# A change to a kernel

A Trainium2 kernel in Tile. Each change is traced through the code before it is run; then its result is given, and at the end why.

## The inputs

The reference program's inputs, by name, type and shape:

~~~text
x: float32 [6250, 128]
src: int32 [206250]
dst: int32 [206250]
edge_attr_48: float32 [206250, 48]
L0_gnn_w_self: float32 [128, 128]
L0_gnn_w_neigh: float32 [128, 128]
L0_gnn_b_neigh: float32 [128]
L1_gnn_Wl: float32 [128, 128]
L1_gnn_bl: float32 [128]
L1_gnn_Wr: float32 [128, 128]
L1_gnn_gn_weight: float32 [128]
L1_gnn_gn_bias: float32 [128]
L1_gnn_mean_scale: float32 [128]
L2_gnn_W: float32 [3, 128, 128]
L2_gnn_att_src: float32 [3, 4, 32]
L2_gnn_att_dst: float32 [3, 4, 32]
L2_gnn_bias: float32 [3, 128]
L3_gnn_u: float32 [64, 16]
L3_gnn_W1: float32 [288, 256]
L3_gnn_b1: float32 [256]
L3_gnn_W2: float32 [256, 128]
L3_gnn_b2: float32 [128]
~~~

## The kernel

This version passes the check below. Parts that the changes do not touch are left out, as marked.

~~~python
from contextlib import ExitStack
import numpy as np
import concourse.bass as bass
import concourse.tile as tile
from concourse import mybir
F32 = mybir.dt.float32
F16 = mybir.dt.float16
BF16 = mybir.dt.bfloat16
F8 = mybir.dt.float8e4
I32 = mybir.dt.int32
I8 = mybir.dt.int8
AF = mybir.ActivationFunctionType
OP = mybir.AluOpType
AX = mybir.AxisListType
PSUM = bass.MemoryType.PSUM
DRAM = bass.MemoryType.DRAM
N = 6250
E = 206250
D = 128
P = 128
NB = 49
NP = NB * P
LAST = N - (NB - 1) * P
NG = NP // 2
NT = 25
SR = 12891
BIGD = 8191
HS = 4096.0
EPS = 1e-5
CH = 512
NCH = 13
BT = 16
DE = 48
# ... lines 34 to 40 stand in the diff
NCHK = 32
RB = [(40, 9), (0, 8), (8, 8), (16, 8), (24, 8), (32, 8)]
LOS = 2048.0
AHEAD = 3.0
LATE = 6
ESR = 16.0
TR = 8192
BIG = 3.3e38
def widths(total, step):
    out = []
    o = 0
    while o < total:
        out.append((o, min(step, total - o)))
        o += step
    return out
class K:
    pass
class Load:
    def __init__(self):
        self.p = self.d = self.a = 0.0
    def step(self, p):
        self.p = max(self.p + p, self.d, self.a)
        self.d = max(self.d, self.p - AHEAD)
        self.a = max(self.a, self.p - AHEAD)
    def add(self, d=0.0, a=0.0):
        self.d += d
        self.a += a
    def pick(self, d, a):
        if self.a + a <= self.d + d:
            self.a += a
            return True
        self.d += d
        return False
def build(ctx, tc, a, out, dbg=None):
    nc = tc.nc
    k = K()
    k.nc, k.tc, k.a, k.out, k.dbg = nc, tc, a, out, dbg or {}
    k.const = ctx.enter_context(tc.tile_pool(name="const", bufs=1))
    k.dram = ctx.enter_context(tc.tile_pool(name="dram", bufs=1, space=DRAM))
    constants(k)
    nc_state(k)
    with ExitStack() as s:
        phase_a(k, s)
    with ExitStack() as s:
        gat(k, s)
    general(k)
    return k
def nc_state(k):
    c = k.const
    k.es = [c.tile([P, NH, NB], F32, name=f"es{i}") for i in range(2)]
    k.ed = [c.tile([P, NH, NB], F32, name=f"ed{i}") for i in range(2)]
    k.mh = [c.tile([P, NCHK, NH], F32, name=f"mh{i}") for i in range(2)]
    k.hd = [k.dram.tile([P, NH, NB, 33], F32, name=f"hd{i}") for i in range(3)]
    k.edr = [k.dram.tile([NH * NB, P], F32, name=f"edr{i}") for i in range(3)]
    k.he = k.dram.tile([2, P, NP], F32, name="he")
    k.x2d = k.dram.tile([P, NB, D], F32, name="x2d")
def constants(k):
    nc, c = k.nc, k.const
    k.identf = c.tile([P, P], F32, name="identf")
    with tc_pool(k, "cj", 1) as p:
        jp = p.tile([P, P], I32, name="jp")
        nc.gpsimd.iota(jp, pattern=[[1, P]], base=0, channel_multiplier=-1)
        nc.vector.tensor_scalar(k.identf, jp, 0.0, None, op0=OP.is_equal)
    k.ident16 = c.tile([P, P], F16, name="ident16")
    nc.vector.tensor_copy(k.ident16, k.identf)
    k.negid16 = c.tile([P, P], F16, name="negid16")
    nc.vector.tensor_scalar(k.negid16, k.identf, -1.0, None, op0=OP.mult)
    k.onesf = c.tile([P, P], F32, name="onesf")
    nc.gpsimd.memset(k.onesf, 1.0)
    k.mhalf = c.tile([P, 8], F32, name="mhalf")
    nc.gpsimd.memset(k.mhalf, -0.5)
    def weight(name, shape):
        t = c.tile(shape, F32, name="w_" + name)
        nc.sync.dma_start(t, k.a[name])
        return t
    def row(name, n):
        t = c.tile([P, n], F32, name="r_" + name)
        src = k.a[name]
        nc.sync.dma_start(t, bass.AP(tensor=src.tensor, offset=src.offset, ap=[[0, P], [1, n]]))
        return t
    k.w_self = weight("w_self", [P, P])
    k.w_neigh = weight("w_neigh", [P, P])
    k.wlT = weight("wlT", [P, P])
    k.wrT = weight("wrT", [P, P])
    k.b_neigh = row("b_neigh", P)
    k.bl = row("bl", P)
# ... lines 127 to 141 left out
    with ExitStack() as s:
        q = s.enter_context(tc_pool(k, "cq", 1))
        ps = s.enter_context(tc_pool(k, "cps", 1, space=PSUM))
# ... lines 145 to 148 left out
        up = ps.tile([P, 2], F32, name="up")
# ... lines 150 to 152 left out
        for i in range(3):
# ... lines 154 to 160 left out
            wp = ps.tile([P, 2 * NH], F32, name="wp")
# ... lines 162 to 182 left out
def phase_a(k, s):
    nc, tc, a = k.nc, k.tc, k.a
    k.keep = s.enter_context(tc.tile_pool(name="keep", bufs=1))
    keep = k.keep
    xx = k.xx = keep.tile([P, NB, D], F32, name="xx")
    h1 = k.h1 = keep.tile([P, NB, 2, D], F16, name="h1")
    base1 = k.base1 = keep.tile([P, NB, D], F32, name="base1")
    xv = a["x"].rearrange("(b p) f -> p b f", p=P)
    for o, w in widths(NB, 13):
        nc.sync.dma_start(xx[:, o:o + w, :], xv[:, o:o + w, :])
# ... lines 193 to 196 left out
    with ExitStack() as sa:
        wa = sa.enter_context(tc.tile_pool(name="wa", bufs=1))
        h0 = wa.tile([P, NB, 2, D], F16, name="h0")
# ... lines 200 to 205 left out
        with ExitStack() as sp:
            prep_l0(k, sp, h0)
        build_a(k, sa, keysT, h0)
    with ExitStack() as sb:
        phase_b(k, sb)
def prep_edges(k, s, keysT):
# ... lines 212 to 214 left out
    ps = s.enter_context(tc.tile_pool(name="peps", bufs=2, space=PSUM))
# ... lines 216 to 228 left out
    cps = ps.tile([P, NT, 9], F32, name="cps")
# ... lines 230 to 252 left out
    for o, w in widths(NT, 5):
        win = q2.tile([P, 5, 2, P], I32, name="win")
        for i in range(w):
            nc.gpsimd.indirect_dma_start(
                out=win[:, i, :, :].rearrange("p a b -> p (a b)"), out_offset=None, in_=a["windows"],
                in_offset=bass.IndirectOffsetOnAxis(ap=r0i[:, o + i:o + i + 1], axis=0))
        sh = [P, w, P]
        dl = q2.tile([P, 5, P], F32, name="dl")[:, :w]
        nc.vector.tensor_tensor(dl, win[:, :w, 0, :], g2[:, o:o + w, None].to_broadcast(sh), op=OP.subtract)
        for j in range(3):
            lj = q2.tile([P, 5, P], F16, name="lj")[:, :w]
            nc.vector.tensor_scalar(lj, dl, float(j), None, op0=OP.is_lt)
            nc.vector.tensor_reduce(cn[:, o:o + w, j], lj, axis=AX.X, op=OP.add)
        nc.vector.tensor_scalar(dl, dl, -1.0, 2.0, op0=OP.max, op1=OP.min)
        inv = q2.tile([P, 5, P], F32, name="inv")[:, :w]
        nc.vector.scalar_tensor_tensor(inv, dl, -1.0, dl, op0=OP.add, op1=OP.mult)
        nc.vector.scalar_tensor_tensor(dl, inv, 128.0, dl, op0=OP.mult, op1=OP.add)
        si = q2.tile([P, 5, P], I32, name="si")[:, :w]
        nc.vector.tensor_scalar(si, win[:, :w, 1, :], 7, None, op0=OP.logical_shift_right)
        rk = q2.tile([P, 5, P], F16, name="rk")[:, :w]
        nc.vector.scalar_tensor_tensor(rk, si, 2.0, dl, op0=OP.mult, op1=OP.add)
        si2 = q2.tile([P, 5, P], I32, name="si2")[:, :w]
        nc.vector.tensor_scalar(si2, win[:, :w, 1, :], 127, None, op0=OP.bitwise_and)
        sp = q2.tile([P, 5, P], F16, name="sp")[:, :w]
        nc.vector.tensor_copy(sp, si2)
        for i in range(w):
            tp = ps.tile([P, 2, P], F16, name="tp")
            nc.tensor.transpose(tp[:, 0, :], rk[:, i, :], k.ident16)
            nc.tensor.transpose(tp[:, 1, :], sp[:, i, :], k.ident16)
            nc.scalar.copy(keysT[:, o + i, :, :], tp)
    st = q.tile([P, 2, 2, NT], F32, name="st")
    for j in range(2):
        nc.vector.tensor_tensor(st[:, j, 0, :], cn[:, :, j + 1], cn[:, :, j], op=OP.subtract)
        nc.vector.scalar_tensor_tensor(st[:, j, 1, :], r0, 16.0, cn[:, :, j + 1], op0=OP.mult, op1=OP.add)
    jq = q.tile([P, 64, 2], F32, name="jq")
    nc.gpsimd.iota(jq, pattern=[[-1, 64], [0, 2]], base=0, channel_multiplier=1, allow_small_or_imprecise_dtypes=True)
    sel = q.tile([P, 2, 2, P], F32, name="sel")
    nc.gpsimd.memset(sel, 0.0)
    for u in range(2):
        for j in range(2):
            nc.vector.tensor_scalar(sel[:, u, j, :].rearrange("p (q j) -> p q j", j=2)[:, :, j:j + 1],
                                    jq[:, :, j:j + 1], float(64 * u), None, op0=OP.is_equal)
    nd = ps.tile([P, 2, 2, NT], F32, name="nd")
    for u in range(2):
        for j in range(2):
            nc.tensor.matmul(nd[:, u, :, :], sel[:, u, j, :], st[:, j, :, :], start=(u == 0 and j == 0), stop=(j == 1),
                             skip_group_check=True)
    deg = k.const.tile([P, 50], F32, name="deg")
    end = k.const.tile([P, 50], F32, name="end")
    for u in range(2):
        nc.vector.tensor_copy(deg.rearrange("p (t u) -> p t u", u=2)[:, :, u], nd[:, u, 0, :])
        nc.vector.tensor_copy(end.rearrange("p (t u) -> p t u", u=2)[:, :, u], nd[:, u, 1, :])
    k.deg, k.end = deg, end
    nc.vector.tensor_scalar(k.rdeg, deg[:, :NB], 1.0, None, op0=OP.max)
    nc.vector.reciprocal(k.rdeg, k.rdeg)
    k.rdegs = k.const.tile([P, NB], F32, name="rdegs")
    nc.vector.tensor_scalar(k.rdegs, k.rdeg, 1.0 / HS, None, op0=OP.mult)
    bad = k.bad = k.const.tile([P, 8], F32, name="bad")
    nc.vector.memset(bad, 0.0)
    f1 = q.tile([P, NT], F32, name="f1")
    f2 = q.tile([P, NT], F32, name="f2")
    nc.vector.tensor_scalar(f1, cn[:, :, 2], 127.5, None, op0=OP.is_gt)
    nc.vector.tensor_scalar(f2, cn[:, :, 0], 0.5, None, op0=OP.is_lt)
    nc.vector.scalar_tensor_tensor(f2, r0, 0.5, f2, op0=OP.is_gt, op1=OP.mult)
    nc.vector.tensor_tensor(f1, f1, f2, op=OP.max)
    nc.vector.memset(f1[64:, NT - 1:], 0.0)
    nc.vector.tensor_reduce(bad[:, 0:1], f1, axis=AX.X, op=OP.max)
    f3 = q.tile([P, 50], F32, name="f3")
    nc.vector.tensor_scalar(f3, deg, float(HALO), None, op0=OP.is_gt)
    nc.vector.tensor_reduce(bad[:, 6:7], f3, axis=AX.X, op=OP.max)
def split(k, pool, hs, hl, n):
    nc = k.nc
    nc.scalar.copy(hl[:, :, 0, :], hs)
    nc.vector.tensor_tensor(hl[:, :, 1, :], hs, hl[:, :, 0, :], op=OP.subtract)
def prep_l0(k, s, h0):
    nc, tc = k.nc, k.tc
    q = s.enter_context(tc.tile_pool(name="pl", bufs=2))
    ps = s.enter_context(tc.tile_pool(name="plps", bufs=2, space=PSUM))
    for o, w in widths(NB, 4):
        hs = q.tile([P, 4, D], F32, name="hs")
        def write(b, rs, nb):
            nc.scalar.activation(hs[:, b, :], k.xx[:, o + b, :], AF.Relu, bias=nb, scale=rs)
        layer_norm(k, q, k.xx[:, o:o + w, :], w, HS, write)
        split(k, q, hs[:, :w, :], h0[:, o:o + w, :, :], w)
        self_term(k, q, ps, hs, w, k.w_self, k.b_neigh, k.xx[:, o:o + w, :], k.xx[:, o:o + w, :])
def self_term(k, q, ps, hs, w, wt, bias, add, dst):
    nc = k.nc
    tp = ps.tile([P, 4, P], F32, name="tps")
    for b in range(w):
        nc.tensor.transpose(tp[:, b, :], hs[:, b, :], k.identf)
    hT = q.tile([P, 4, P], F32, name="hT")
    nc.scalar.mul(hT[:, :w, :], tp[:, :w, :], 1.0 / HS)
    mp = ps.tile([P, 4, P], F32, name="mps")
    for b in range(w):
        nc.tensor.matmul(mp[:, b, :], hT[:, b, :], wt, start=True, stop=True)
    if add is None:
        nc.vector.tensor_tensor(dst, mp[:, :w, :], bias[:, None, :].to_broadcast([P, w, P]), op=OP.add)
    else:
        nc.gpsimd.tensor_tensor(add, add, bias[:, None, :].to_broadcast([P, w, P]), op=OP.add)
        nc.vector.tensor_tensor(dst, mp[:, :w, :], add, op=OP.add)
def aggregate(k, ag, a_t, h, o, b0, w):
    nc = k.nc
    cols = slice(b0 * P, (b0 + w) * P)
    for sb in range(NB):
        for i in range(2):
            nc.tensor.matmul(ag[:, cols], h[:, sb, i, :], a_t[:, sb, cols], start=(sb == 0 and i == 0), stop=False,
                             skip_group_check=True)
            if (2 * sb + i) * w % 4 == 0:
                yield
    for b in range(b0, b0 + w):
        for i in range(2):
            nc.tensor.matmul(ag[:, b * P:(b + 1) * P], h[:, o + b, i, :], k.negid16, start=False,
                             stop=(b == b0 + w - 1 and i == 1), skip_group_check=True)
    yield
class Work:
    def __init__(self):
        self.q = []
    def add(self, steps):
        self.q.append(steps)
    def run(self, n=None):
        while self.q and n != 0:
            if next(self.q[0], self) is self:
                self.q.pop(0)
            else:
                n = None if n is None else n - 1
def run(steps, n=None):
    while steps is not None and n != 0:
        if next(steps, steps) is steps:
            return
        n = None if n is None else n - 1
def build_a(k, s, keysT, h0):
    nc, tc = k.nc, k.tc
    c1 = s.enter_context(tc.tile_pool(name="ba1", bufs=1, side="right"))
    ap = s.enter_context(tc.tile_pool(name="baA", bufs=2))
    oh = s.enter_context(tc.tile_pool(name="baO", bufs=2, side="right"))
    q = s.enter_context(tc.tile_pool(name="baQ", bufs=1))
    pm = s.enter_context(tc.tile_pool(name="baM", bufs=2, space=PSUM))
    pg = s.enter_context(tc.tile_pool(name="baG", bufs=2, space=PSUM))
    pp = s.enter_context(tc.tile_pool(name="baP", bufs=1, space=PSUM))
    io = c1.tile([P, P, BT], F16, name="io")
    nc.gpsimd.iota(io, pattern=[[1, P], [0, BT]], base=0, channel_multiplier=0, allow_small_or_imprecise_dtypes=True)
    def onehots(c, at, wb, work, each, ready=None):
        for u in range(wb * 4):
            t, g0 = divmod(c * 256 + u * BT, P)
            L = oh.tile([P, P, BT], F16, name="L")
            R = oh.tile([P, 98, BT], F16, name="R")
            nc.vector.tensor_tensor(R, io[:, :98, :], keysT[:, t, 0, None, g0:g0 + BT].to_broadcast([P, 98, BT]),
                                    op=OP.is_equal)
            nc.vector.tensor_tensor(L, io, keysT[:, t, 1, None, g0:g0 + BT].to_broadcast([P, P, BT]),
                                    op=OP.is_equal)
            for v in range(2):
                M = pm.tile([P, 8, P], F32, name="M")
                for g in range(8):
                    nc.tensor.matmul(M[:, g, :98], L[:, :, v * 8 + g], R[:, :, v * 8 + g], start=True, stop=True,
                                     skip_group_check=True)
                col = u * 32 + v * 16
                nc.scalar.activation(at[:, :, col:col + 16].rearrange("p s (g j) -> p s g j", j=2),
                                     M[:, :, :98].rearrange("p g (s j) -> p s g j", j=2), AF.Copy, saturate=True)
                work.run(each)
            if u % 4 == 3:
                b = u // 4
                blk = at[:, 4 * c + b, b * P:(b + 1) * P]
                nc.vector.tensor_tensor(blk, blk, k.ident16, op=OP.add, saturate=False)
                if ready:
                    ready(b)
        r, h = (c // 2, c % 2) if c < 12 else (5, 2)
        nc.sync.dma_start(k.adram[r][:, :, h * CH:h * CH + wb * P].rearrange("s p w -> p s w"), at[:, :, :wb * P])
        if "A" in k.dbg:
            nc.sync.dma_start(k.dbg["A"][:, :, c * CH:c * CH + wb * P].rearrange("s p w -> p s w"), at[:, :, :wb * P])
    def finish(o, ag, wb):
        agT = q.tile([P, CH], F32, name="agT")
        nc.scalar.copy(agT[:, :wb * P], ag[:, :wb * P])
        mp = pp.tile([P, 4, P], F32, name="mps")
        for b in range(wb):
            nc.tensor.matmul(mp[:, b, :], agT[:, b * P:(b + 1) * P], k.w_neigh, start=True, stop=True)
        yield
        for b in range(wb):
            nc.vector.scalar_tensor_tensor(k.xx[:, o + b, :], mp[:, b, :], k.rdegs[:, o + b:o + b + 1],
                                           k.xx[:, o + b, :], op0=OP.mult, op1=OP.add)
        yield
        hs = q.tile([P, 4, D], F32, name="hs")
        def write(b, rs, nb):
            nc.scalar.activation(hs[:, b, :], k.xx[:, o + b, :], AF.Relu, bias=nb, scale=rs)
        layer_norm(k, q, k.xx[:, o:o + wb, :], wb, HS, write)
        if "x1" in k.dbg:
            nc.sync.dma_start(k.dbg["x1"][:, o:o + wb, :], k.xx[:, o:o + wb, :])
        yield
        split(k, q, hs[:, :wb, :], k.h1[:, o:o + wb, :, :], wb)
        yield
        self_term(k, q, pp, hs, wb, k.wrT, k.bl, None, k.base1[:, o:o + wb, :])
        nc.vector.scalar_tensor_tensor(k.xx[:, o:o + wb, :], hs[:, :wb, :], 1.0 / HS, k.xx[:, o:o + wb, :],
                                       op0=OP.mult, op1=OP.add)
    work = Work()
    order = [NCH - 1] + list(range(NCH - 1))
    for n, c in enumerate(order):
        wb = min(4, NB - 4 * c)
        at = ap.tile([P, NB, CH], F8, name="at")
        ag = [pg.tile([P, CH], F32, name="ag") for _ in range(2)]
        last = n >= NCH - SPLIT
        groups = [(0, 3), (3, 1)] if last else [(0, 2), (2, 2)] if wb == 4 else [(0, 1)]
        def ready(b):
            for g, (o, w) in enumerate(groups):
                if o <= b < o + w and (last or b == o + w - 1):
                    b0, bw = (b, 1) if last else (o, w)
                    work.add(aggregate(k, ag[g], at, h0, 4 * c, b0, bw))
                    if b == o + w - 1:
                        work.add(finish(4 * c + o, ag[g][:, o * P:], w))
        onehots(c, at, wb, work, 4, ready)
    work.run()
def edge_scans(k, s):
    nc, a = k.nc, k.a
    q1 = s.enter_context(tc_pool(k, "es1", 1, side="right"))
    q3 = s.enter_context(tc_pool(k, "es3", 3, side="right"))
    q2 = s.enter_context(tc_pool(k, "es2", 2, side="right"))
    k.esum = k.dram.tile([P, EP, DE], F32, name="esum")
    k.emax = k.dram.tile([P, EP, DE], F32, name="emax")
    pieces = [(o - HALO, w) for o, w in widths(HALO + EP, PIECE)]
    assert pieces[1][0] == 0
    W = PIECE + 1
    fs = q1.tile([P, len(pieces), W], BF16, name="fs")
    fx = q1.tile([P, len(pieces), W], BF16, name="fx")
    src = a["edge_attr"]
    def load(i):
        o, n = pieces[i]
        mx = q3.tile([P, W, DE], F32, name="mx")
        nc.gpsimd.dma_start(mx[:, 1:n + 1, :].rearrange("p n f -> p (n f)"),
                            bass.AP(tensor=src.tensor, offset=src.offset + (o + HALO) * DE,
                                    ap=[[EP * DE, P], [1, n * DE]]))
        return mx
    def flags():
        n1 = HALO + EP + 1
        seq = q2.tile([P, W, DE], F32, name="sm").rearrange("p n f -> p (n f)")[:, :n1].bitcast(I32)
        nc.sync.dma_start(seq, a["dseq"])
        lt = q2.tile([P, W, DE], F32, name="sm").rearrange("p n f -> p (n f)")[:, :n1 - 1]
        nc.vector.tensor_tensor(lt, seq[:, 1:], seq[:, :-1], op=OP.is_lt)
        nc.vector.tensor_reduce(k.bad[:, 1:2], lt, axis=AX.X, op=OP.max)
        nc.vector.memset(fs, 0.0)
        m = (len(pieces) - 1) * PIECE
        nc.vector.tensor_tensor(fs[:, :len(pieces) - 1, 1:], seq[:, 1:m + 1].rearrange("p (i n) -> p i n", n=PIECE),
                                seq[:, :m].rearrange("p (i n) -> p i n", n=PIECE), op=OP.is_equal)
        n = pieces[-1][1]
        nc.vector.tensor_tensor(fs[:, len(pieces) - 1, 1:n + 1], seq[:, m + 1:m + n + 1], seq[:, m:m + n], op=OP.is_equal)
        nc.vector.tensor_scalar(fx, fs, 2.0, -1.0, op0=OP.mult, op1=OP.add)
        nc.vector.tensor_scalar(fx, fx, BIG, None, op0=OP.mult)
    nxt = load(0)
    flags()
    yield
    psm = pmx = None
    for i, (o, n) in enumerate(pieces):
        mx = nxt
        if i + 1 < len(pieces):
            nxt = load(i + 1)
        sm = q2.tile([P, W, DE], F32, name="sm")
        for t, prev, c0, f, op0, op1 in ((sm, psm, 0.0, fs, OP.mult, OP.add), (mx, pmx, -BIG, fx, OP.min, OP.max)):
            if prev is None:
                nc.vector.memset(mx[:, 0, :], c0)
            else:
                nc.vector.tensor_copy(mx[:, 0, :], prev)
            for c in range(DE):
                nc.vector.tensor_tensor_scan(t[:, :n + 1, c], f[:, i, :n + 1], mx[:, :n + 1, c], c0, op0=op0, op1=op1)
                if c % 4 == 3:
                    yield
            if o >= 0:
                nc.gpsimd.dma_start((k.esum if t is sm else k.emax)[:, o:o + n, :], t[:, 1:n + 1, :])
        psm, pmx = sm[:, n, :], mx[:, n, :]
        yield
def tc_pool(k, name, bufs, **kw):
    return k.tc.tile_pool(name=name, bufs=bufs, **kw)
def phase_b(k, s):
    pp = s.enter_context(tc_pool(k, "bP", 2, space=PSUM))
    p1 = s.enter_context(tc_pool(k, "bS", 1, space=PSUM))
    sums = p1.tile([P, 4, P], F32, name="sums")
    sqs = p1.tile([P, 4, P], F32, name="sqs")
    qs = s.enter_context(tc_pool(k, "bsh", 1))
    k.shift = qs.tile([P, P], F32, name="shift")
    scans = edge_scans(k, s)
    run(scans, 1)
    with ExitStack() as s1:
        second_layer(k, s1, pp, sums, sqs, scans)
    q = s.enter_context(tc_pool(k, "bN", 2))
    q1 = s.enter_context(tc_pool(k, "bN1", 1))
    pg = s.enter_context(tc_pool(k, "bNP", 4, space=PSUM))
    graph_norm(k, q1, q, pg, sums, sqs, scans)
    run(scans)
def second_layer(k, s, pp, sums, sqs, scans):
    nc = k.nc
    ap = s.enter_context(tc_pool(k, "bA", 6))
    q = s.enter_context(tc_pool(k, "bQ", 2))
    pg = s.enter_context(tc_pool(k, "bG", 2, space=PSUM))
    q1 = s.enter_context(tc_pool(k, "bQ1", 1))
# ... lines 543 to 545 left out
    f = k.base1
    for c in range(NCH):
        wb = min(4, NB - 4 * c)
        o = 4 * c
        r, h = (c // 2, c % 2) if c < 12 else (5, 2)
        ag = pg.tile([P, CH], F32, name="ag")
        for t in range(7):
            at = ap.tile([P, 7, CH], F8, name="at")
            nc.sync.dma_start(at[:, :, :wb * P],
                              k.adram[r][7 * t:7 * t + 7, :, h * CH:h * CH + wb * P].rearrange("s p w -> p s w"))
            junk = q1.tile([P, 7, CH], F8, name="junk")
            nc.scalar.activation(junk[:, :, :wb * P], at[:, :, :wb * P], AF.Relu, bias=m8,
                                 accum_out=over[:, c * 7 + t:c * 7 + t + 1], saturate=False)
            for i in range(7):
                for v in range(2):
                    nc.tensor.matmul(ag[:, :wb * P], k.h1[:, 7 * t + i, v, :], at[:, i, :wb * P],
                                     start=(t == 0 and i == 0 and v == 0), stop=False, skip_group_check=True)
            run(scans, 4)
        for b in range(wb):
            for v in range(2):
                nc.tensor.matmul(ag[:, b * P:(b + 1) * P], k.h1[:, o + b, v, :], k.negid16, start=False,
                                 stop=(b == wb - 1 and v == 1), skip_group_check=True)
        agT = q.tile([P, CH], F32, name="agT")
        nc.scalar.copy(agT[:, :wb * P], ag[:, :wb * P])
        mp = pp.tile([P, 4, P], F32, name="mps")
        for b in range(wb):
            nc.tensor.matmul(mp[:, b, :], agT[:, b * P:(b + 1) * P], k.wlT, start=True, stop=True)
        for b in range(wb):
            nc.vector.scalar_tensor_tensor(f[:, o + b, :], mp[:, b, :], k.rdegs[:, o + b:o + b + 1], f[:, o + b, :],
                                           op0=OP.mult, op1=OP.add)
        nc.scalar.activation(f[:, o:o + wb, :], f[:, o:o + wb, :], AF.Gelu)
        fv = f[:, o:o + wb, :]
        if c == 0:
            m0 = pp.tile([P, 4, P], F32, name="mps")
            nc.tensor.matmul(m0, k.onesf, fv, start=True, stop=True)
            nc.vector.tensor_reduce(k.shift, m0.rearrange("p b f -> p f b"), axis=AX.X, op=OP.add)
            nc.vector.scalar_tensor_tensor(k.shift, k.shift, 1.0 / CH, k.mean_scale, op0=OP.mult, op1=OP.mult)
        df = q.tile([P, 4, P], F32, name="df")
        nc.gpsimd.tensor_tensor(df[:, :wb, :], fv, k.shift[:, None, :].to_broadcast([P, wb, P]), op=OP.subtract)
        nc.scalar.activation(df[:, :wb, :], df[:, :wb, :], AF.Square)
        for acc, t in ((sums, fv), (sqs, df[:, :wb, :])):
            if wb == 4:
# ... lines 588 to 592 left out
def graph_norm(k, q1, q, pp, sums, sqs, scans):
    nc = k.nc
    f = k.base1
# ... lines 596 to 620 left out
    def one(o, w):
        bc = [P, w, P]
        x = k.xx[:, o:o + w, :]
# ... lines 624 to 636 left out
    def three(o, w, chunk):
        nc.vector.scalar_tensor_tensor(nb[:, o:o + w], mv[:, o:o + w, 0], -1.0, rs[:, o:o + w], op0=OP.mult, op1=OP.mult)
        hs = q.tile([P, 3, D], F32, name="hs2")
        for b in range(w):
            nc.scalar.activation(hs[:, b, :], k.xx[:, o + b, :], AF.Relu, bias=nb[:, o + b:o + b + 1],
                                 scale=rs[:, o + b:o + b + 1])
        return project(k, q, pp, hs, o, w, 0, chunk)
    ch = widths(NB, 3)
    live = []
    for i in range(len(ch) + 7):
# ... lines 647 to 650 left out
        for steps in live:
            run(steps, 1)
        if 0 <= i - 3 < len(ch):
            live.append(three(*ch[i - 3], i - 3))
            run(live[-1], 1)
        live = live[-4:]
        run(scans, 2)
    if "x2" in k.dbg:
        nc.sync.dma_start(k.dbg["x2"], k.xx)
# ... lines 660 to 664 left out
def project(k, q, ps, hs, o, w, layer, chunk):
    nc = k.nc
    tp = ps.tile([P, 4, P], F32, name="mps")
    hT = q.tile([P, 3, P], F32, name="phT")
    for b in range(w):
        nc.tensor.transpose(tp[:, b, :], hs[:, b, :], k.identf)
# ... lines 671 to 675 left out
    mp = ps.tile([P, 4, P], F32, name="mps").rearrange("p a b -> p (a b)")[:, :3 * HW].rearrange(
# ... lines 677 to 694 left out
def gat(k, s):
# ... lines 696 to 702 left out
    pools.ps = s.enter_context(tc_pool(k, "gps", 8, space=PSUM))
# ... lines 704 to 707 left out
def layer_terms(k, pools, layer):
# ... lines 709 to 719 left out
    t1 = pools.ps.tile([P, 4, P], F32, name="mps")
# ... lines 721 to 750 left out
    for u in range(2):
        t2 = pools.ps.tile([P, 4, P], F32, name="mps")
# ... lines 753 to 780 left out
def gat_layer(k, pools, layer):
# ... lines 782 to 784 left out
    with ExitStack() as s:
# ... lines 786 to 793 left out
        for r, (b0, nb) in enumerate(RB):
            first, last = r == 0, r == len(RB) - 1
            W = nb * P
            ad = k.adram[b0 // 8]
            A = []
            for t in range(7):
                at = pools.A.tile([P, 7, 9 * P], F8, name="at")
# ... lines 801 to 808 left out
            else:
                tf = leaky_part(k, pools, A, X, T, nb)
                units, over = nb * NB + 2 * LATE + 1, (NH - 1) * NB - 8 if last else NH * NB
            every = 8 if layer < 2 else 7
            for h in range(NH):
                if last and h == NH - 1:
                    run(side)
                    run(tf)
                    side = combine(k, q, layer, v, b0, nb, U, T, o, 0, h)
# ... lines 818 to 823 left out
                nc.gpsimd.dma_start(eb, er[h * NB + b0:h * NB + b0 + nb, :].rearrange("b p -> (b p)")[None, :]
                                    .to_broadcast([P, W]))
                hp = [bank(pools) for _ in range(3)]
                for sb in range(NB):
# ... lines 828 to 851 left out
                    if lag <= n0 < over:
                        run(tf, units * (n0 + 1) // over - units * n0 // over)
                    with k.tc.issue_after(masked.ins):
                        if n0 % every == every - 1 and not done:
                            run(side, 1)
                        if not first and n0 % 4 == 3:
                            run(extra, 1)
                done = (U, hp, h, nb)
            run(tf)
            run(side)
            if last:
                evacuate(k, *done)
                run(combine(k, q, layer, v, b0, nb, U, T, o, NH - 1, NH))
                side = None
            else:
                side = combine(k, q, layer, v, b0, nb, U, T, o, 0, NH)
            if layer < 2:
                after = forward(k, q2, pools.ps, o, b0, nb, layer + 1)
            else:
                after = mlp(k, pools, q3, q, o, b0, nb)
            side = (x for g in (side, after) if g for x in g)
        run(side)
        run(extra)
# ... lines 875 to 883 left out
def bank(pools):
    return pools.ps.tile([P, 4, P], F32, name="mps").rearrange("p a b -> p (a b)")
def forward(k, q, ps, o, b0, nb, layer):
    for x, w in widths(nb, 3):
        yield from project(k, q, ps, o[:, x:x + w, :], b0 + x, w, layer, k.chunk)
        k.chunk += 1
def leaky_head(k, pools, A, X, T, nb, h):
    nc = k.nc
    tp = [bank(pools) for _ in range(2)]
# ... lines 893 to 899 left out
    for _ in range(LATE):
# ... lines 901 to 908 left out
def leaky_part(k, pools, A, X, T, nb):
    nc = k.nc
    def finish(b, tp):
        pv = tp.rearrange("p h (l c) -> p h l c", l=2)
        nc.scalar.mul(T[:, b, :, :], pv[:, :, 1, :], 1.0 / LOS)
        nc.vector.tensor_tensor(T[:, b, :, :], T[:, b, :, :], pv[:, :, 0, :], op=OP.add)
        k.load.add(0.25, 0.3)
    prev = None
    for b in range(nb):
        tp = bank(pools)[:, :264].rearrange("p (h c) -> p h c", h=NH)
        for sb in range(NB):
# ... lines 920 to 922 left out
            if sb == 2 * LATE and prev:
                finish(*prev)
            yield
        prev = b, tp
    for _ in range(2 * LATE):
        yield
    finish(*prev)
    yield
def combine(k, q, layer, v, b0, nb, U, T, o, h0, h1):
    nc = k.nc
    n = h1 - h0
    cost = 0.06 + n * nb * 0.034
    UE, UF = U[:, :nb, h0:h1, 0, :], U[:, :nb, h0:h1, 1, :]
    sh = [P, nb, n, 33]
    def tgt(e):
        return e[:, h0:h1, b0:b0 + nb].rearrange("p h b -> p b h")[:, :, :, None].to_broadcast(sh)
    nc.vector.tensor_tensor(UF, UF, T[:, :nb, h0:h1], op=OP.subtract)
# ... lines 940 to 952 left out
    nc.vector.tensor_tensor(rd, rd, v.hx[:, None, h0:h1].to_broadcast([P, nb, n]), op=OP.mult)
    ov = o[:, :, h0 * HC:h1 * HC]
# ... lines 955 to 958 left out
    nc.vector.tensor_tensor(ov, ov, k.gbias[layer][:, None, h0 * HC:h1 * HC].to_broadcast([P, nb, n * HC]), op=OP.add)
# ... lines 960 to 970 left out
    if f"go{layer}" in k.dbg and h1 == NH:
        nc.sync.dma_start(k.dbg[f"go{layer}"][:, b0:b0 + nb, :], o)
    k.load.add(cost)
    yield
def edge_part(k, s, pools):
# ... lines 976 to 986 left out
    for o, w in widths(NB, 4):
        f1 = q1.tile([96, 4, P], F32, name="f1")
        f2 = q1.tile([48, 4, P], F32, name="f2")
        for b in range(w):
# ... lines 991 to 998 left out
            tp = pools.ps.tile([P, 4, P], F32, name="mps")
# ... lines 1000 to 1005 left out
        for m in range(2):
            hp = pools.ps.tile([P, 4, P], F32, name="mps")
# ... lines 1008 to 1014 left out
def mlp(k, pools, q, q1, ov, b0, nb):
    nc = k.nc
    x2 = q1.tile([P, 9, P], F32, name="e")[:, :nb]
    nc.sync.dma_start(x2, k.x2d[:, b0:b0 + nb, :])
    nc.gpsimd.tensor_tensor(ov, ov, x2, op=OP.add)
    yield
    for o, w in widths(nb, 4):
        x3 = ov[:, o:o + w, :]
        hs = q.tile([P, 4, P], F32, name="h3")
        def write(b, rs, nb_):
            nc.scalar.activation(hs[:, b, :], x3[:, b, :], AF.Relu, bias=nb_, scale=rs)
# ... lines 1026 to 1028 left out
        tp = pools.ps.tile([P, 4, P], F32, name="mps")
        for b in range(w):
            nc.tensor.transpose(tp[:, b, :], hs[:, b, :], k.identf)
# ... lines 1032 to 1034 left out
        nc.gpsimd.tensor_tensor(x3, x3, hs[:, :w, :], op=OP.add)
# ... lines 1036 to 1040 left out
        nc.sync.dma_start(hid[:, :, :w, :].rearrange("p m b n -> p m (b n)"),
                          k.he[:, :, (b0 + o) * P:(b0 + o + w) * P].rearrange("m p n -> p m n"))
        hp = [pools.ps.tile([P, 4, P], F32, name="mps") for _ in range(2)]
# ... lines 1044 to 1051 left out
        op = pools.ps.tile([P, 4, P], F32, name="mps")
# ... lines 1053 to 1060 left out
        lo = b0 + o
# ... lines 1062 to 1067 left out
def general(k):
    nc, tc = k.nc, k.tc
    with ExitStack() as s:
        q = s.enter_context(tc_pool(k, "fl", 1))
        ps = s.enter_context(tc_pool(k, "flp", 1, space=PSUM))
        b1 = q.tile([P, 1], F32, name="b1")
        nc.vector.tensor_reduce(b1, k.bad, axis=AX.X, op=OP.max)
        tp = ps.tile([1, P], F32, name="tp")
# ... lines 1076 to 1085 left out
class General:
    def __init__(self, k, s):
# ... lines 1088 to 1090 left out
        self.ps = s.enter_context(tc_pool(k, "geP", 1, space=PSUM))
# ... lines 1092 to 1118 left out
    def turn(self, x, w=P):
        tp = self.ps.tile([P, P], F32, name="gtp")
# ... lines 1121 to 1130 left out
    def edges(self, body):
        nc, k = self.nc, self.k
        win = k.a["windows"].rearrange("r (s p) -> r s p", s=2)
        with self.tc.For_i(0, EP, 1) as i:
# ... lines 1135 to 1139 left out
            tp = self.ps.tile([P, P], F32, name="gtp")
# ... lines 1141 to 1152 left out
    def add_rows(self, name, di, S, v):
        w = self.t[name].shape[1]
        cp = self.ps.tile([P, HW], F32, name="cp")
# ... lines 1156 to 1159 left out
    def max_cols(self, S, v, w):
# ... lines 1161 to 1164 left out
        for f in range(w):
            tp = self.ps.tile([P, P], F32, name="gtp")
# ... lines 1167 to 1183 left out
    def two(self, h, wh, g, wg, bias):
        nc = self.nc
        mp = self.ps.tile([P, P], F32, name="gmp")
# ... lines 1187 to 1193 left out
    def col_sum(self, acc, t, at):
# ... lines 1195 to 1197 left out
        mp = self.ps.tile([P, P], F32, name="gmp")
        nc.tensor.matmul(mp, self.k.onesf, t, start=True, stop=True)
        nc.vector.tensor_tensor(acc, acc, mp, op=OP.add)
    def heads(self, at, x, layer):
        nc = self.nc
        xT = self.turn(x)
        mp = self.ps.tile([P, HW], F32, name="cp")
# ... lines 1205 to 1229 left out
    def go(self):
# ... lines 1231 to 1240 left out
        def first(at):
            x = self.load(at(a["x"]), D, "x")
            g, _ = self.neighbours(at)
            y = self.two(self.norm(x, "h"), k.w_self, g[:, :D], k.w_neigh, k.b_neigh)
# ... lines 1245 to 1249 left out
        def second(at):
            h = self.load(at(t["h"]), 132, "h")
            g, _ = self.neighbours(at)
            f = self.two(h[:, :D], k.wrT, g[:, :D], k.wlT, k.bl)
# ... lines 1254 to 1296 left out
        self.blocks(self.last)
        nc.sync.dma_start(k.out, t["o"][:N, :])
    def attention(self, layer):
# ... lines 1300 to 1318 left out
        def finish(at):
            s = self.load(at(t["s"]), 132, "s").rearrange("p (h c) -> p h c", c=33)
            r = q.tile([P, NH], F32, name="rs")
            nc.vector.reciprocal(r, s[:, :, HC])
            o = q.tile([P, D], F32, name="go")
            nc.vector.tensor_tensor(o.rearrange("p (h c) -> p h c", c=HC), s[:, :, :HC],
                                    r[:, :, None].to_broadcast([P, NH, HC]), op=OP.mult)
            nc.vector.tensor_tensor(o, o, self.k.gbias[layer], op=OP.add)
            e = q.tile([P, D], F32, name="ge")
            nc.vector.tensor_scalar(e, o, 0.0, None, op0=OP.min)
            nc.scalar.activation(e, e, AF.Exp)
            nc.vector.tensor_scalar(o, o, 0.0, -1.0, op0=OP.max, op1=OP.add)
            nc.vector.tensor_tensor(o, o, e, op=OP.add)
            if layer < 2:
                self.heads(at, o, layer + 1)
            else:
                x = self.load(at(t["x"]), D, "x")
                nc.vector.tensor_tensor(x, x, o, op=OP.add)
                nc.sync.dma_start(at(t["x"]), x)
        self.blocks(finish)
    def last(self, at):
# ... lines 1340 to 1355 left out
        op = self.ps.tile([P, P], F32, name="gop")
        for m in range(2):
            hp = self.ps.tile([P, P], F32, name="gmp")
# ... lines 1359 to 1369 left out
def layout(i):
# ... lines 1371 to 1381 left out
    r["w_self"] = f["L0_gnn_w_self"]
    r["w_neigh"] = f["L0_gnn_w_neigh"]
    r["b_neigh"] = f["L0_gnn_b_neigh"]
    r["wlT"] = f["L1_gnn_Wl"].T
    r["wrT"] = f["L1_gnn_Wr"].T
    r["bl"] = f["L1_gnn_bl"]
# ... lines 1388 to 1393 left out
        at = np.zeros((NH, HC, 2, NH), np.float32)
# ... lines 1395 to 1410 left out
def kernel(**inputs):
    import concourse.bacc as bacc
    from concourse.bass_utils import run_bass_kernel_spmd
# ... lines 1414 to 1424 left out
~~~

## The check

Each version is built for the chip and then run in the instruction-level simulator with its race detector on. The run must end, and the outputs must be finite and agree with the reference within bounds. A version can fail by a data race, a semaphore race, a deadlock, NaN or inf, wrong values, a read of memory that it has not written, or a refusal by the build. The simulator fills memory that was never written with NaN and refuses most reads of bytes that still belong to an earlier tile. Tile gives a tile its slot at its first write; tiles of one tag take their slots in the order in which the code first writes them, while other ready work may be reordered; a deadlock over slots is found when the kernel is built.

## Change 1, to the kernel above

~~~diff
--- before.py
+++ after.py
@@ -34,7 +34,7 @@
 EP = 1612
 PIECE = 72
 HALO = 72
-SPLIT = 3
+SPLIT = 13
 NH = 4
 HC = 32
 HW = 136
~~~

### Trace

1. The diff has one hunk: `SPLIT = 3` becomes `SPLIT = 13`. Among the printed lines it is read only in `build_a`, at `last = n >= NCH - SPLIT`. It steers `groups`, the `ready` closure, the column ranges of `aggregate` into the `ag` PSUM tiles, and which `finish` generators are queued. Through `finish` it touches `k.xx`, `k.h1` and `k.base1`. No pool or tag changes.

2. Value of `last`. `NCH` is 13, so the test was `n >= 10` and is now `n >= 0`: true on all 13 trips. `groups = [(0, 3), (3, 1)] if last else ...` therefore always yields the two-group list, and the arm `[(0, 1)]` for a narrow chunk is no longer reachable.

3. Middle trip, n=6. `order = [NCH - 1] + list(range(NCH - 1))` gives c=5, `wb`=4. `ready(0)`, `ready(1)` and `ready(2)` match group (0, 3); each queues a one-block `aggregate`, and at b=2 `b == o + w - 1` holds, so `finish(20, ag[0][:, 0:], 3)` is queued. `ready(3)` matches (3, 1), queues `aggregate` over columns 384:512 of `ag[1]`, then `finish(23, ag[1][:, 384:], 1)`. All four blocks are finished. The last trip, n=12 with c=11, does the same for blocks 44 to 47.

4. Do three aggregates in one bank damage each other? Each has `start=(sb == 0 and i == 0)`, which clears the bank's written-bits. The Trainium skill's PSUM page says `first_mm` clears bits and not data over the bank and quadrants. `Work.run` exhausts `self.q[0]` before the next generator, and matmuls complete in program order, so block 0's sum is complete before block 1's start clears bits. Block 1 only writes its own columns. This closes.

5. Does the work queue fall behind and hold `at` too long? One-block `aggregate` yields at multiples of 4 up to 96, 25 times, and once at the end: 26. Four make 104, plus four yields for each of two `finish` generators: 112. `work.run(each)` gives 16 units × 2 × 4 = 128 steps per chunk. The remainder drains early in the next chunk, while `at` has two slots. No cycle over slots appears.

6. First trip, n=0: c=12 and `wb = min(4, 49 - 48)` = 1. `onehots` loops `for u in range(wb * 4)`, u = 0..3; only u=3 meets `u % 4 == 3`, so the only call is `ready(0)`. Group (0, 3) matches: `b0, bw = (0, 1)`, and `aggregate(k, ag[0], at, h0, 48, 0, 1)` is queued. Then `if b == o + w - 1` compares 0 with 2: false. Blocks 1 and 2 do not exist in this chunk, so `finish(48, ...)` is never queued. Before the change `groups` was [(0, 1)], and 0 == 0 queued it.

7. Does something else write what that `finish` would have written? `split(k, q, hs[:, :wb, :], k.h1[:, o:o + wb, :, :], wb)` is the printed writer of `h1`, and `self_term(..., k.base1[:, o:o + wb, :])` the printed first writer of `base1`. The other calls cover blocks 0 to 47. Final `work.run()` only drains what was queued. Lines 193 to 196, after the allocations, are left out; no printed line initializes block 48 of `h1` or `base1`. `xx[:, 48]` does hold the layer-0 term, but without its neighbour update and without the `hs` term that `finish` adds.

8. Who reads block 48? In `second_layer` at c=0, t=6, i=6, the matmul takes `k.h1[:, 7 * t + i, v, :]`, that is block 48, as stationary operand. Every chunk repeats it, so every destination's sum includes those unwritten bytes; a zero in `at` does not neutralize a NaN. Chunk 12 also reads `h1[:, 48]` against `k.negid16` and `f[:, 48, :]` through `k.base1`.

9. Other possible faults: `ag[0]` of chunk 12 is written and never read, which merely releases it; `ag[1]` of that trip is never written, as with the former single group. Neither blocks later tiles.

10. The deciding fault is certain on every schedule: `finish` for block 48 is dropped because a three-block group never reaches its last block. The first consequence met is the `second_layer` matmul reading never-written `h1[:, 48]`. If the simulator reports the fill rather than the read, the same defect shows as NaN. The forecast is an unwritten read, ahead of NaN.

Verdict before the run: it reads memory that it has not written, or goes out of bounds (chance of passing: 2 in 100).

### Result

The version read memory that it had not written, or went out of bounds.

~~~text
RuntimeError: Attempt to read data for sbuf tensor h1_174 (id: 46) accessed memory that's uninitialized
~~~

## Trying a fix

Steps 6 to 8 found it. The message's `h1_174` is the tile `h1`, whose block 48 only the dropped `finish(48, ...)` would write. A repair must give the one-block chunk the group `(0, 1)`, whatever `last` says, and keep `SPLIT = 13` for the four-block chunks.

~~~diff
--- before.py
+++ after.py
@@ -450,5 +450,5 @@
         ag = [pg.tile([P, CH], F32, name="ag") for _ in range(2)]
         last = n >= NCH - SPLIT
-        groups = [(0, 3), (3, 1)] if last else [(0, 2), (2, 2)] if wb == 4 else [(0, 1)]
+        groups = [(0, 1)] if wb == 1 else [(0, 3), (3, 1)] if last else [(0, 2), (2, 2)]
         def ready(b):
             for g, (o, w) in enumerate(groups):
~~~

On the trip with `wb` = 1, `ready(0)` now meets 0 == 0 + 1 - 1 and queues `finish(48, ...)`, so `h1`, `base1` and `xx` of block 48 are written as before. The other trips repeat what the last three already did. Queued work is 26 or 30 steps per block against 32 steps run, so `at` does not wait in a cycle. A slot conflict or numeric surprise hidden by the first fault is the small remaining risk. Chance of passing: 94 in 100.

The patched version passed the check.

The pass confirms that block 48's `finish` was all that this check found missing. The patch cures the fault: the queue gains the dropped generator and no order beyond it. It gives up nothing of substance, since `SPLIT = 13` still puts the twelve four-block chunks on the three-and-one path. The patched version was not run on a chip.

## Why change 1 failed

The rule comes from the code: a chunk's `finish` is queued only by a call `ready(b)` with `b == o + w - 1`, so each group that holds a block of the chunk must end at a block that the chunk has. Before the change, `SPLIT = 3` let `last` start at n=10, so the one-block chunk at n=0 took `[(0, 1)]`.

A chip would be harmed (not run): stale SBUF bytes would enter every chunk's sum, `base1[:, 48]` would lack its term, and `xx[:, 48]` its neighbour update.

The trace in hindsight. The forecast was right. Step 6 decided it: one call, `ready(0)`, against a group that ends at block 2. Steps 7 and 8 carried that to the writer and the reader. Step 5's count, 112 steps against 128, holds for a four-block chunk, and the pass agrees with it.

Step 7 rested partly on the left-out lines 193 to 196; the message settles that they do not write all of h1. Step 10's doubt between an unwritten read and NaN is settled too. That the matmul of step 8 is the first reader remains likely. The unwritten `base1[:, 48]` of step 7 is the same omission, and the patched version does not have it.

To carry over. When a constant widens a special path to more loop trips, run that path on the short chunk and check that the condition queuing its final step is still reached for each block. Here the short chunk came first in `order`.
